# A change to a kernel

A Trainium2 kernel in raw Bass. Each change is traced through the code before it is run; then its result is given, and at the end why.

## The inputs

From the reference program:

~~~python
kernel_name = 'mk_macaron_d1_jaxref_r8_368061'
_drawn_inputs = setup_inputs
def setup_inputs(seed: int=0):
    np.random.seed(seed)
    _w = jnp.asarray
    def _L0_attn_setup():
        import jax, jax.numpy as jnp
        import numpy as np
        B, T, D = (8, 512, 128)
        def log_g(x):
            return jnp.where(x >= 0, jnp.log(jnp.maximum(x, 0) + 0.5), -jax.nn.softplus(-x))
        key = jax.random.key(seed)
        kx, kf, ki, kh = jax.random.split(key, 4)
        s = 1.0 / np.sqrt(D).astype(np.float32)
        return {'x': jax.random.normal(kx, (B, T, D), dtype=jnp.float32), 'Wf': jax.random.normal(kf, (D, D), dtype=jnp.float32) * s, 'Wi': jax.random.normal(ki, (D, D), dtype=jnp.float32) * s, 'Wh': jax.random.normal(kh, (D, D), dtype=jnp.float32) * s}
    _L0_attn_in = _L0_attn_setup()
    def _L0_ffn_setup():
        import jax, jax.numpy as jnp
        import numpy as np
        EPS = 1e-08
        def _ternary_linear(x, w):
            alpha = jnp.mean(jnp.abs(w))
            w_t = jnp.sign(w) * (jnp.abs(w) > 0.5 * alpha).astype(w.dtype)
            w_q = w + jax.lax.stop_gradient(w_t - w)
            d = x.shape[-1]
            rms = jnp.sqrt(jnp.sum(x * x, axis=-1, keepdims=True)) / jnp.sqrt(jnp.asarray(d, x.dtype))
            x_norm = x / (rms + EPS)
            return jnp.einsum('bsd,fd->bsf', x_norm, w_q)
        key = jax.random.key(seed)
        k1, k2, k3 = jax.random.split(key, 3)
        d_model, d_ff = (128, 512)
        B, S = (4, 512)
        x = jax.random.normal(k1, (B, S, d_model), dtype=jnp.float32)
        w_up = jax.random.normal(k2, (d_ff, d_model), dtype=jnp.float32) * 0.02
        w_down = jax.random.normal(k3, (d_model, d_ff), dtype=jnp.float32) * 0.02
        return {'x': x, 'w_up': w_up, 'w_down': w_down}
    _L0_ffn_in = _L0_ffn_setup()
    _d = {'L0_attn_x': _L0_attn_in['x'], 'L0_attn_Wf': _L0_attn_in['Wf'], 'L0_attn_Wi': _L0_attn_in['Wi'], 'L0_attn_Wh': _L0_attn_in['Wh'], 'L0_ffn_w_up': _L0_ffn_in['w_up'], 'L0_ffn_w_down': _L0_ffn_in['w_down']}
    _x0 = _d['L0_attn_x']
    _d['L0_attn_x'] = jax.random.normal(jax.random.fold_in(jax.random.key(seed), 1), (32, 256, 128), dtype=_x0.dtype)
    del _x0
    return _d
def setup_inputs(seed=0):
    import zlib
    import numpy as np
    out = dict(_drawn_inputs(seed))
    spreads = {}
    factors = {}
    for name, (base, spread) in spreads.items():
        noise = np.random.default_rng([zlib.crc32(name.encode()), seed]).standard_normal(out[name].shape)
        drawn = base * np.exp(spread * noise) if base else spread * noise
        out[name] = jnp.asarray(drawn.astype(out[name].dtype))
    for name, factor in factors.items():
        out[name] = (out[name] * factor).astype(out[name].dtype)
    return out
~~~

## The kernel

This version passes the check below. Parts that the changes do not touch are left out, as marked.

~~~python
from contextlib import ExitStack
import concourse.bass as bass
from concourse import mybir
F32 = mybir.dt.float32
F16 = mybir.dt.float16
BF16 = mybir.dt.bfloat16
ALU = mybir.AluOpType
ACT = mybir.ActivationFunctionType
AXIS = mybir.AxisListType
P = 128
TILES = 4
GT = TILES * P
LN_EPS = 1e-5
RMS_EPS = 1e-8
H_SPLIT = 0.5
XN_SPLIT = 4096.0
POOL_TILES = 2
BY_ACT = 4
HALF = P // 2
OFF_DIAGONAL = -float(2 ** 60)
def build_macaron(nc, x_in, w_f, w_i, w_h, w_up, w_down, x_out):
    batch, seq, d = x_in.shape
    dff = w_up.shape[0]
    chunks = dff // P
    tiles = batch * seq // P
    groups = tiles // TILES
# ... lines 27 to 29 left out
    with ExitStack() as ctx:
        def sb(name, shape, dt=F32):
            return ctx.enter_context(nc.sbuf_tensor(name, shape, dt))
        def sem(name):
            return ctx.enter_context(nc.semaphore(name))
        X = sb("X", [P, tiles, d])
        ident = sb("ident", [P, P])
        ident16 = sb("ident16", [P, P], BF16)
        off_diag = sb("off_diag", [P, TILES, HALF], BF16)
        ones = sb("ones", [P, P])
        half = sb("half", [P, TILES, 3])
        minus_half = sb("minus_half", [P, TILES])
        up_raw = sb("up_raw", [P, chunks, d])
        down_raw = sb("down_raw", [P, dff])
        gate_raw = sb("gate_raw", [P, 3, d])
        below = sb("below", [P, 2, dff])
        abs_junk = sb("abs_junk", [P, 2, dff])
        abs_sum = sb("abs_sum", [P, 2])
        limit = sb("limit", [P, 4])
        up_w = sb("up_w", [P, dff], F16)
        down_w = sb("down_w", [P, chunks, d], F16)
        down_w_half = sb("down_w_half", [P, chunks, d], F16)
        gate_w = sb("gate_w", [P, 3, d])
        st = sb("st", [P, 3, 2, TILES, 6])
        mv = [sb(f"mv{l}", [P, tiles, 4]) for l in range(3)]
        neg_mean = [sb(f"neg_mean{l}", [P, tiles]) for l in range(3)]
        shift = [None, sb("shift1", [P, tiles]), sb("shift2", [P, 2 * TILES])]
        rstd1 = sb("rstd1", [P, tiles])
        scale = [sb("scale0", [P, tiles, 2]), None, sb("scale2", [P, tiles, 2])]
# ... lines 59 to 77 left out
        T = ctx.enter_context(nc.psum_tensor("T", [P, GT], F32))
        G = ctx.enter_context(nc.psum_tensor("G", [P, TILES, P], F32))
        U01 = ctx.enter_context(nc.psum_tensor("U01", [P, 2, GT], F32))
        U23 = ctx.enter_context(nc.psum_tensor("U23", [P, 2, GT], F32))
        Y = ctx.enter_context(nc.psum_tensor("Y", [P, 2, TILES, d], F32))
        U = [U01, U23]
        Z = [[U01[:, 0, :], U01[:, 1, :], U23[:, 0, :]],
             [U23[:, 1, :], Y[:, 0].rearrange("p t d -> p (t d)"), Y[:, 1].rearrange("p t d -> p (t d)")]]
        O = G
        def z(g):
            if g == 1:
                return [Z[1][0], Z[0][0], Z[0][1]]
            return [Z[0][0], Z[1][1], Z[0][2]] if g == 2 else Z[g % 2]
        LAST = 2 * groups - 1
        scaled = cand[:, 0, :].rearrange("p (t d) -> p t d", d=d)
        def gram_of(F):
            return T[:].rearrange("p (t e) -> p t e", e=P) if F == LAST else G
        def down_tile(F, t):
            return U01[:, t // 2, t % 2 * d:(t % 2 + 1) * d] if F == LAST else Y[:, F % 2, t, :]
        total = [G[:, 0, 0:1], U23[:, 1, 0:1]]
        x_loaded = [sem(f"x_loaded{g}") for g in range(groups)]
        x_stored = sem("x_stored")
        w_up_loaded, w_down_loaded, w_gate_loaded = sem("w_up_loaded"), sem("w_down_loaded"), sem("w_gate_loaded")
        consts_set, ident_zero, floor_set = sem("consts_set"), sem("ident_zero"), sem("floor_set")
        wsum_done, wtotal_done, limit_done = sem("wsum_done"), sem("wtotal_done"), sem("limit_done")
        mask_done = sem("mask_done")
        below_done, ternary_done = sem("below_done"), sem("ternary_done")
        down_limit, below_down = sem("down_limit"), sem("below_down")
        w_turned, gate_taken = sem("w_turned"), sem("gate_taken")
        var_first, den_first, xn_first = sem("var_first"), sem("den_first"), sem("xn_first")
        stats_done = [sem(f"stats_done{l}") for l in range(3)]
        mv_done = [sem(f"mv_done{l}") for l in range(3)]
        var_set = [sem(f"var_set{l}") for l in range(3)]
        root_done = [sem(f"root_done{l}") for l in range(3)]
        den_done = [sem(f"den_done{l}") for l in range(3)]
        rstd_done = [sem(f"rstd_done{l}") for l in range(3)]
        shift_done = [None, sem("shift_done1"), sem("shift_done2")]
        xn_act_ready = sem("xn_act_ready")
        xn_ready, xt_ready, xt_taken, hi_ready = sem("xn_ready"), sem("xt_ready"), sem("xt_taken"), sem("hi_ready")
# ... lines 117 to 123 left out
        gate_ready, sig_done, cand_done = sem("gate_ready"), sem("sig_done"), sem("cand_done")
        inject_done, scan_done = sem("inject_done"), sem("scan_done")
        turned_back, rnn_added = sem("turned_back"), sem("rnn_added")
        block = ctx.enter_context(nc.Block())
        def cols(g, n=TILES):
            return slice(g * TILES, g * TILES + n)
        def rides_with(F):
            l, k = (0, F) if F < groups else (2, F - groups)
            return (l, k + 5) if k + 5 < groups else None
        def rider(l, g):
            return None if g < 5 else g - 5 if l == 0 else g - 5 + groups
        alone = [F for F in range(2 * groups) if not rides_with(F)]
        def rstd(l, c):
            return rstd1[:, c:c + 1] if l == 1 else scale[l][:, c, 0:1]
        def y_factor(F, t):
            if not rides_with(F):
                return y_scale[:, F % 4, t:t + 1]
            l, g = rides_with(F)
            return scale[l][:, g * TILES + t, 1:2]
        def y_ready(engine, F):
            if rides_with(F):
                l, g = rides_with(F)
                engine.wait_ge(rstd_done[l], g + 1)
            else:
                engine.wait_ge(y_scale_done, alone.index(F) + 1)
        def by_both(n):
            return groups + 2 <= n <= 2 * groups
        def of_ffn(F):
            return F % groups
        def diagonal_by_max(F):
            return F >= 2 * groups - 4 or F == groups - 2
        def up_within_down(F):
            return 2 * groups - 4 <= F < LAST
        @block.sync
        def _(sp):
            for g in range(groups):
                sp.dma_start(X[:, cols(g), :], x_src[:, cols(g), :]).then_inc(x_loaded[g], 16)
                if g == 1:
                    sp.dma_start(up_raw[:], w_up.rearrange("(c p) d -> p c d", p=P)).then_inc(w_up_loaded, 16)
                    sp.dma_start(down_raw[:], w_down).then_inc(w_down_loaded, 16)
                    for n, w in enumerate((w_h, w_i, w_f)):
                        sp.dma_start(gate_raw[:, n, :], w).then_inc(w_gate_loaded, 16)
            for g in range(groups - 2):
                sp.wait_ge(ffn_added, groups + g + 1)
                sp.dma_start(x_dst[:, cols(g), :], X[:, cols(g), :]).then_inc(x_stored, 16)
            sp.wait_ge(last_added, 1)
            sp.dma_start(x_dst[:, tiles - 4:tiles - 2, :], X[:, tiles - 4:tiles - 2, :]).then_inc(x_stored, 16)
            sp.wait_ge(pool_added, 1)
            sp.dma_start(x_dst[:, tiles - 8:tiles - 6, :], X[:, tiles - 8:tiles - 6, :]).then_inc(x_stored, 16)
            sp.wait_ge(rows_added, 1)
            sp.dma_start(x_dst[:, tiles - 6:tiles - 4, :], X[:, tiles - 6:tiles - 4, :]).then_inc(x_stored, 16)
            sp.wait_ge(x_stored, 16 * (groups + 2))
        @block.gpsimd
        def _(pool):
# ... lines 178 to 185 left out
            def gram_constants():
                eng.memset(ident16[:], 0.0).then_inc(ident_zero, 1)
                eng.memset(off_diag[:], OFF_DIAGONAL).then_inc(ident_zero, 1)
                pool.wait_ge(ident_zero, 3)
                eng.affine_select(out=ident16[:], in_=ident16[:], compare_op=ALU.not_equal, fill=1.0, base=0,
                                  pattern=[[-1, P]], channel_multiplier=1).then_inc(consts_set, 1)
                for n in range(2):
                    eng.affine_select(out=off_diag[:], in_=off_diag[:], compare_op=ALU.not_equal, fill=0.0, base=-n * HALF,
                                      pattern=[[0, TILES], [-1, HALF]], channel_multiplier=1).then_inc(mask_done, 1)
                    pool.wait_ge(mask_done, n + 1)
            def ln_moments(l, g):
                pool.wait_ge(mv_done[l], g + 1)
                eng.tensor_scalar(mv[l][:, cols(g), 2], mv[l][:, cols(g), 1], RMS_EPS ** 2, LN_EPS * RMS_EPS ** 2,
                                  ALU.mult, ALU.add).then_inc(var_set[l], 1)
                eng.tensor_scalar(neg_mean[l][:, cols(g)], mv[l][:, cols(g), 0], -1.0, 1.0,
                                  ALU.mult, ALU.mult).then_inc(var_set[l], 1)
            def ln_roots(l, g):
                F = rider(l, g)
                w = 2 if F is None else 3
                pool.wait_ge(var_set[l], 2 * (g if l == 0 else g + 1))
                if F is not None:
                    pool.wait_ge(ssq_done, F + 1)
                eng.tensor_tensor(root[l][:, g % 2, :, 0:w], mv[l][:, cols(g), 1:1 + w], half[:, :, 0:w],
                                  ALU.pow).then_inc(root_done[l], 1)
                pool.wait_ge(root_done[l], g + 1)
                if F is None:
                    eng.tensor_tensor(den[l][:, g % 2, :, 0], root[l][:, g % 2, :, 0], root[l][:, g % 2, :, 1],
                                      ALU.add).then_inc(den_done[l], 1)
                else:
                    pool.wait_ge(floor_set, 2)
                    eng.tensor_tensor(den[l][:, g % 2], root[l][:, g % 2, :, 0::2], root[l][:, g % 2, :, 1::2],
                                      ALU.add).then_inc(den_done[l], 1)
            def first_roots():
                pool.wait_ge(var_first, 1)
                eng.tensor_tensor(root[0][:, 0, :, 0:2], mv[0][:, cols(0), 1:3], half[:, :, 0:2], ALU.pow).then_inc(root_done[0], 1)
            def rnn_scales(g):
                pool.wait_ge(var_set[1], 2 * (g + 1))
                eng.tensor_tensor(rstd1[:, cols(g)], var_eps[:, g % 2, :], minus_half[:],
                                  ALU.pow).then_inc(rstd_done[1], 1)
                pool.wait_ge(rstd_done[1], g + 1)
                eng.tensor_tensor(shift[1][:, cols(g)], neg_mean[1][:, cols(g)], rstd1[:, cols(g)],
                                  ALU.mult).then_inc(shift_done[1], 1)
            def norm(n):
                l, g = divmod(n, groups)
                pool.wait_ge(rstd_done[l], g + 1)
                if n >= 2:
                    pool.wait_ge(xt_ready, n - 1)
                for t in range(POOL_TILES if by_both(n) else TILES):
                    c = g * TILES + t
                    m = eng.tensor_scalar(xn[:, n % 2, t, :], X[:, c, :], neg_mean[l][:, c:c + 1], rstd(l, c),
                                          ALU.add, ALU.mult)
                m.then_inc(xn_ready, 1)
            def rms_step(F):
                par = F % 2
                pool.wait_ge(ssq_done, F + 1)
                eng.tensor_tensor(rms[:, par, :], ssq[:, par, :], half[:, :, 0], ALU.pow).then_inc(rms_ready, 1)
                pool.wait_ge(rms_ready, alone.index(F) + 1)
                eng.tensor_scalar(rms_den[:, F % 4, :], rms[:, par, :], 2.0 / dff ** 0.5, 2.0 * H_SPLIT * RMS_EPS,
                                  ALU.mult, ALU.add).then_inc(rms_den_done, 1)
            def inject_step(g):
                pool.wait_ge(cand_done, g + 1)
                pool.wait_ge(sig_done, 3 * g + 2)
                if g >= 2:
                    pool.wait_ge(scan_done, g - 1)
                eng.tensor_tensor(inject[:, g % 2, :], sig_i[:, g % 2, :], cand[:, g % 2, :], ALU.mult).then_inc(inject_done, 1)
            gram_constants()
            for l in (0, 2):
                eng.memset(root[l][:, :, :, 3], 2.0 * H_SPLIT * RMS_EPS).then_inc(floor_set, 1)
            first_roots()
            ln_moments(0, 1)
            ln_roots(0, 1)
            norm(1)
            ln_moments(0, 2)
            ln_roots(0, 2)
            for g in range(2, 4):
                ln_moments(0, g + 1)
                norm(g)
                ln_roots(0, g + 1)
            norm(4)
            ln_moments(0, 5)
            ln_roots(0, 5)
            ln_moments(0, 6)
# ... lines 268 to 308 left out
                    ln_moments(2, q + 4)
            rms_step(2 * groups - 2)
            rms_step(2 * groups - 1)
            pool.wait_ge(scaled_done, 1)
            eng.tensor_tensor(X[:, tiles - 8:tiles - 6, :], X[:, tiles - 8:tiles - 6, :], scaled[:, 0:2, :], ALU.add).then_inc(pool_added, 1)
        @block.scalar
        def _(act):
            eng = nc.scalar
            act.preload_act_table(ACT.Gelu)
            def weight_sum(n):
                act.wait_ge((w_up_loaded, w_down_loaded)[n], 16)
                eng.activation(abs_junk[:, n, :], down_raw[:] if n else up_raw[:].rearrange("p c d -> p (c d)"), ACT.Abs,
                               accum_out=abs_sum[:, n:n + 1]).then_inc(wsum_done, 1)
            def high_part(F):
                n = F if F < groups else F + groups
                act.wait_ge(xt_ready, n + 1)
                if F >= 2:
                    act.wait_ge(up_ready, 2 * F - 2)
                eng.mul(xt_hi[:, F % 2, :], T[:], XN_SPLIT).then_inc(hi_ready, 1)
            def rnn_moments(g):
                act.wait_ge(mv_done[1], g + 1)
                if g >= 2:
                    act.wait_ge(rstd_done[1], g - 1)
                eng.activation(var_eps[:, g % 2, :], mv[1][:, cols(g), 1], ACT.Copy, bias=LN_EPS).then_inc(var_set[1], 1)
                eng.mul(neg_mean[1][:, cols(g)], mv[1][:, cols(g), 0], -1.0).then_inc(var_set[1], 1)
            def last_moments(g):
                act.wait_ge(mv_done[2], g + 1)
                eng.activation(mv[2][:, cols(g), 2], mv[2][:, cols(g), 1], ACT.Copy, bias=LN_EPS * RMS_EPS ** 2,
                               scale=RMS_EPS ** 2).then_inc(var_set[2], 1)
                eng.mul(neg_mean[2][:, cols(g)], mv[2][:, cols(g), 0], -1.0).then_inc(var_set[2], 1)
            def norm_tile(n, t):
                l, g = divmod(n, groups)
                act.wait_ge(shift_done[l], g + 1)
                act.wait_ge(xt_ready, n - 1)
                c = g * TILES + t
                eng.activation(xn[:, n % 2, t, :], X[:, c, :], ACT.Identity, bias=shift[l][:, c:c + 1],
                               scale=rstd(l, c)).then_inc(xn_act_ready, 1)
            def gelu(F, part):
                act.wait_ge(up_ready, 2 * F + part + 1)
                eng.activation(U[part][:], U[part][:], ACT.Gelu, scale=1.0 / XN_SPLIT).then_inc(gelu_done, 1)
            def h_high(F, part):
                act.wait_ge(gelu_done, 2 * F + part + 1)
                if F >= 2:
                    act.wait_ge(down_done, F - 1)
                eng.mul(h_hi[:, F % 2, 2 * part:2 * part + 2, :], U[part][:], H_SPLIT).then_inc(h_hi_done, 1)
            def scale_rows(F):
                y_ready(act, F)
                act.wait_ge(down_done, F + 1)
                for t in range(TILES):
                    m = eng.activation(scaled[:, t, :], down_tile(F, t), ACT.Identity, scale=y_factor(F, t))
                m.then_inc(scaled_done, 1)
            def gelu_chunk(c):
                if c == 0:
                    act.wait_ge(up_ready, 2 * LAST + 2)
                eng.activation(U[1][:, c, :], U[1][:, c, :], ACT.Gelu, scale=1.0 / XN_SPLIT).then_inc(gelu_done, 1)
            def h_high_chunk(c):
                act.wait_ge(gelu_done, 2 * LAST + 2 + c)
                eng.mul(h_hi[:, LAST % 2, 2 + c, :], U[1][:, c, :], H_SPLIT).then_inc(h_hi_done, 1)
            def copy_turned(g):
                act.wait_ge(xt_ready, groups + g + 1)
                if g >= 2:
                    act.wait_ge(gate_ready, 3 * (g - 1))
                eng.copy(xt[:, g % 2, :], T[:]).then_inc(xt_taken, 1)
            def gate(g, n):
                act.wait_ge(gate_ready, 3 * g + n + 1)
                if n == 1 and g >= 2:
                    act.wait_ge(inject_done, g - 1)
                out = (sig_h[:, g % 2, :], sig_i[:, g % 2, :], z(g)[2])[n]
                eng.activation(out, z(g)[n], ACT.Sigmoid).then_inc(sig_done, 1)
            def turned(n):
                if groups <= n < 2 * groups:
                    copy_turned(n - groups)
                elif n < 3 * groups:
                    high_part(n if n < groups else n - groups)
            def sum_squares(F):
                act.wait_ge(gram_done, F + 1)
                if not rides_with(F) and alone.index(F) >= 2:
                    act.wait_ge(rms_ready, alone.index(F) - 1)
                for t in range(TILES):
                    if rides_with(F):
                        l, g = rides_with(F)
                        m = eng.activation(square_junk[:, F % 2, t, 0:HALF], G[:, t, 0:HALF], ACT.Relu, scale=4.0 / dff,
                                           accum_out=mv[l][:, g * TILES + t, 3:4])
                    else:
                        m = eng.activation(square_junk[:, F % 2, t, 0:HALF], G[:, t, 0:HALF], ACT.Relu,
                                           accum_out=ssq[:, F % 2, t:t + 1])
                m.then_inc(ssq_done, 1)
            def ffn(F, n_next):
                gelu(F, 0)
                turned(n_next)
                h_high(F, 0)
                if F < LAST:
                    gelu(F, 1)
                    h_high(F, 1)
                else:
                    for c in range(2):
                        gelu_chunk(c)
                        h_high_chunk(c)
                if F not in (0, groups) and not diagonal_by_max(F - 1):
                    sum_squares(F - 1)
            def down_limit_step():
                eng.mul(limit[:, 3:4], total[1], -0.5 / (dff * d)).then_inc(down_limit, 1)
            def down_below():
                act.wait_ge(w_turned, 2)
                act.wait_ge(down_limit, 1)
                eng.activation(below[:, 1, :], Y[:, 1].rearrange("p t d -> p (t d)"), ACT.Sign, bias=limit[:, 3:4],
                               scale=-1.0).then_inc(below_down, 1)
                act.wait_ge(below_down, 1)
                eng.activation(below[:, 1, :], below[:, 1, :], ACT.Relu).then_inc(below_down, 1)
            weight_sum(0)
            weight_sum(1)
            act.wait_ge(wtotal_done, 2)
            down_limit_step()
            high_part(0)
            down_below()
            ffn(0, 1)
            act.wait_ge(w_turned, 3)
            eng.copy(gate_w[:], G[:, 0:3, :]).then_inc(gate_taken, 1)
            for k in range(1, groups):
                ffn(k, k + 1)
                if 11 <= k < groups - 1:
                    rnn_moments(k - 11)
            act.preload_act_table(ACT.Sigmoid)
            gate(0, 0)
            turned(groups + 1)
            gate(0, 1)
            norm_tile(groups + 2, 2)
            norm_tile(groups + 2, 3)
# ... lines 437 to 480 left out
        def _(pe):
            def weight_total(n):
                pe.wait_ge(wsum_done, n + 1)
                pe.matmul(total[n], ones[:], abs_sum[:, n:n + 1], start=True, stop=True).then_inc(wtotal_done, 1)
            def turn_first():
                for t in range(TILES):
                    pe.wait_ge(xn_first, t + 1)
                    m = pe.transpose(T[:, t * P:(t + 1) * P], xn[:, 0, t, :], ident[:])
                m.then_inc(xt_ready, 1)
            def turn(n):
                pe.wait_ge(xn_ready, n)
                if by_both(n):
                    pe.wait_ge(xn_act_ready, 2 * (n - groups - 1))
                pe.wait_ge(xt_taken, n)
                for t in range(TILES):
                    m = pe.transpose(T[:, t * P:(t + 1) * P], xn[:, n % 2, t, :], ident[:])
                m.then_inc(xt_ready, 1)
            def up(F, part):
                n = F if F < groups else F + groups
                if part == 0:
                    pe.wait_ge(xt_taken, n + 1)
                if F == 0:
                    pe.wait_ge(ternary_done, 1)
                elif F == groups:
                    pe.wait_ge(sig_done, 3 * groups - 4 + 2 * part)
                    pe.wait_ge(cand_done, groups - 1 + part)
                    if part == 1:
                        pe.wait_ge(scan_done, groups - 1)
                else:
                    pe.wait_ge(h_lo_done, 2 * F + part - 1)
                for c in range(2):
                    f0 = (2 * part + c) * P
                    pe.matmul(U[part][:, c, :], up_w[:, f0:f0 + P], xt_hi[:, F % 2, :], start=True, stop=False)
                    m = pe.matmul(U[part][:, c, :], up_w[:, f0:f0 + P], xt_lo[:, F % 2, :], start=False, stop=True)
                m.then_inc(up_ready, 1)
            def gram(F, part=None):
                pe.wait_ge(h_lo_done, 2 * F + (1 if part == 0 else 2))
                if part != 1:
                    gram_free(F)
                    mask(F)
                for t in range(TILES):
                    for c in range(chunks) if part is None else (2 * part, 2 * part + 1):
                        m = products(F, t, c, t == TILES - 1 and c == chunks - 1)
                if part != 0:
                    m.then_inc(gram_done, 1)
            def gram_free(F):
                if F == 0:
                    pe.wait_ge(consts_set, 5)
                    pe.wait_ge(mask_done, 2)
                    pe.wait_ge(gate_taken, 1)
                elif F == groups:
                    pe.wait_ge(rnn_added, groups)
                if F >= 1:
                    pe.wait_ge(ssq_done, F)
            def mask(F):
                for n in range(2):
                    pe.matmul(gram_of(F)[n * HALF:(n + 1) * HALF, :, 0:HALF], ident16[:, n * HALF:(n + 1) * HALF], off_diag[:],
                              start=True, stop=False, tile_position=(0, n * HALF))
            def products(F, t, c, last):
                for right in (h_hi, h_lo):
                    for n in range(2):
                        e = slice(t * P + n * HALF, t * P + (n + 1) * HALF)
                        m = pe.matmul(gram_of(F)[n * HALF:(n + 1) * HALF, t, 0:HALF], h_hi[:, F % 2, c, e], right[:, F % 2, c, e],
                                      start=False, stop=last and right is h_lo, tile_position=(0, n * HALF))
                return m
            def last_gram(c):
                pe.wait_ge(h_lo_done, 2 * LAST + max(c, 1))
                if c == 0:
                    mask(LAST)
                for t in range(TILES):
                    m = products(LAST, t, c, t == TILES - 1 and c == chunks - 1)
                if c == chunks - 1:
                    m.then_inc(gram_done, 1)
# ... lines 554 to 568 left out
            def gate(g, n):
# ... lines 570 to 573 left out
                elif g == 1:
# ... lines 575 to 578 left out
                    else:
                        pe.wait_ge(sig_done, 2)
                elif g == 2:
                    if n == 0:
                        pe.wait_ge(sig_done, 5)
                    elif n == 1:
                        pe.wait_ge(ffn_added, groups - 1)
                    else:
                        pe.wait_ge(scan_done, 1)
                elif g == 3:
                    if n == 0:
                        pe.wait_ge(cand_done, 2)
                    elif n == 1:
                        pe.wait_ge(sig_done, 8)
                    else:
                        pe.wait_ge(ffn_added, groups)
                elif n == 0:
                    pe.wait_ge(cand_done, g - 1)
                    pe.wait_ge(sig_done, 3 * (g - 1))
                    pe.wait_ge(scan_done, g - 1)
                pe.matmul(z(g)[n], gate_w[:, n, :], xt[:, g % 2, :], start=True, stop=True).then_inc(gate_ready, 1)
            def turn_back(g):
                pe.wait_ge(scan_done, g + 1)
                if g == 0:
                    pe.wait_ge(ssq_done, groups)
                else:
                    pe.wait_ge(rnn_added, g)
                for t in range(TILES):
                    m = pe.transpose(O[:, t, :], hidden[:, g % 2, t * P:(t + 1) * P], ident[:])
                m.then_inc(turned_back, 1)
            def keep_busy(out, n):
                for _ in range(n):
                    pe.matmul(out, ones[:], ones[:], start=True, stop=True)
            pe.wait_ge(consts_set, 4)
            keep_busy(U01[:, 0, 0:P], 8)
            pe.wait_ge(w_up_loaded, 16)
            for c in range(chunks):
                m = pe.transpose(Y[:, 0, c, :], up_raw[:, c, :], ident[:])
            m.then_inc(w_turned, 1)
            weight_total(0)
            weight_total(1)
            turn_first()
            pe.wait_ge(w_down_loaded, 16)
            for c in range(chunks):
                m = pe.transpose(Y[:, 1, c, :], down_raw[:, c * P:(c + 1) * P], ident[:])
            m.then_inc(w_turned, 1)
            pe.wait_ge(w_gate_loaded, 48)
            pe.wait_ge(limit_done, 1)
            for n in range(3):
                m = pe.transpose(G[:, n, :], gate_raw[:, n, :], ident[:])
            m.then_inc(w_turned, 1)
            up(0, 0)
            turn(1)
            pe.wait_ge(down_limit, 1)
            up(0, 1)
            keep_busy(Y[:, 0, 0, :], 8)
            for k in range(1, groups):
                up(k, 0)
                turn(k + 1)
                gram(k - 1, 0)
                up(k, 1)
                gram(k - 1, 1)
                down(k - 1)
            turn(groups + 1)
            for n in range(3):
# ... lines 644 to 651 left out
            for r in range(2, groups - 1):
# ... lines 653 to 655 left out
                if r < groups - 2:
                    turn_back(r - 1)
            gate(groups - 1, 0)
            turn(2 * groups)
            gate(groups - 1, 1)
            gate(groups - 1, 2)
            up(groups, 0)
            turn_back(groups - 3)
            up(groups, 1)
            turn(2 * groups + 1)
            turn_back(groups - 2)
            turn_back(groups - 1)
            for k in range(1, groups):
                if not up_within_down(groups + k - 1):
                    up(groups + k, 0)
                if k + 1 < groups:
                    turn(2 * groups + k + 1)
                halves = 1 < k and not up_within_down(groups + k - 1)
                if halves:
                    gram(groups + k - 1, 0)
                up(groups + k, 1)
                gram(groups + k - 1, 1 if halves else None)
                if up_within_down(groups + k):
                    down(groups + k - 1, range(0, 2))
# ... lines 680 to 685 left out
            last_gram(1)
            last_gram(2)
            down(LAST - 1, [1])
            last_gram(3)
            down(LAST - 1, [2, 3])
            down(LAST)
        @block.vector
        def _(dve):
            vec = nc.vector
            def up_limits():
                dve.wait_ge(wtotal_done, 1)
                for sign in range(2):
                    m = vec.tensor_scalar(limit[:, sign:sign + 1], total[0], (0.5 if sign == 0 else -0.5) / (dff * d), None,
                                          ALU.mult)
                m.then_inc(limit_done, 1)
            def down_limits():
                dve.wait_ge(down_limit, 1)
                vec.tensor_scalar(limit[:, 2:3], limit[:, 3:4], -1.0, None, ALU.mult).then_inc(limit_done, 1)
            def up_below():
                dve.wait_ge(w_turned, 1)
                dve.wait_ge(limit_done, 1)
                vec.tensor_scalar(below[:, 0, :], Y[:, 0].rearrange("p t d -> p (t d)"), limit[:, 1:2], None,
                                  ALU.is_lt).then_inc(below_done, 1)
            def ternary(n):
                if n:
                    dve.wait_ge(below_down, 2)
                    dve.wait_ge(limit_done, 2)
                else:
                    dve.wait_ge(below_done, 1)
                out = down_w[:].rearrange("p c d -> p (c d)") if n else up_w[:]
                vec.scalar_tensor_tensor(out=out, in0=Y[:, n].rearrange("p t d -> p (t d)"), scalar=limit[:, 2 * n:2 * n + 1],
                                         in1=below[:, n, :], op0=ALU.is_gt, op1=ALU.subtract).then_inc(ternary_done, 1)
            def stats(l, g, part=range(TILES)):
                dve.wait_ge(x_loaded[g], 16)
                for t in part:
                    m = vec.bn_stats(st[:, l, g % 2, t, :], X[:, g * TILES + t, :])
                if TILES - 1 in part:
                    m.then_inc(stats_done[l], 1)
            def mean_var(l, g):
                dve.wait_ge(stats_done[l], g + 1)
                for t in range(TILES):
                    m = vec.bn_aggr(mv[l][:, g * TILES + t, 0:2], st[:, l, g % 2, t, :])
                m.then_inc(mv_done[l], 1)
            def scales(l, g):
                dve.wait_ge(den_done[l], g if l == 0 else g + 1)
                if rider(l, g) is None:
                    vec.reciprocal(scale[l][:, cols(g), 0], den[l][:, g % 2, :, 0]).then_inc(rstd_done[l], 1)
                else:
                    vec.reciprocal(scale[l][:, cols(g), :], den[l][:, g % 2]).then_inc(rstd_done[l], 1)
            def shift_last(g):
                dve.wait_ge(rstd_done[2], g + 1)
                vec.tensor_tensor(shift[2][:, cols(g)], neg_mean[2][:, cols(g)], scale[2][:, cols(g), 0],
                                  ALU.mult).then_inc(shift_done[2], 1)
            def first_variances():
                dve.wait_ge(mv_done[0], 1)
                vec.tensor_scalar(mv[0][:, cols(0), 2], mv[0][:, cols(0), 1], RMS_EPS ** 2, LN_EPS * RMS_EPS ** 2,
                                  ALU.mult, ALU.add).then_inc(var_first, 1)
            def first_norm():
                dve.wait_ge(root_done[0], 1)
                vec.tensor_tensor(den[0][:, 0, :, 0], root[0][:, 0, :, 0], root[0][:, 0, :, 1],
                                  ALU.add).then_inc(den_first, 1)
                dve.wait_ge(den_first, 1)
                vec.reciprocal(scale[0][:, cols(0), 0], den[0][:, 0, :, 0]).then_inc(rstd_done[0], 1)
                dve.wait_ge(rstd_done[0], 1)
                for t in range(TILES):
                    vec.tensor_scalar(xn[:, 0, t, :], X[:, t, :], mv[0][:, t, 0:1], rstd(0, t),
                                      ALU.subtract, ALU.mult).then_inc(xn_first, 1)
            def low_part(F):
                dve.wait_ge(hi_ready, F + 1)
                vec.scalar_tensor_tensor(out=xt_lo[:, F % 2, :], in0=T[:], scalar=XN_SPLIT, in1=xt_hi[:, F % 2, :],
                                         op0=ALU.mult, op1=ALU.subtract).then_inc(xt_taken, 1)
            def h_low(F, part):
                dve.wait_ge(h_hi_done, 2 * F + part + 1)
                vec.scalar_tensor_tensor(out=h_lo[:, F % 2, 2 * part:2 * part + 2, :], in0=h_hi[:, F % 2, 2 * part:2 * part + 2, :],
                                         scalar=-1.0 / H_SPLIT, in1=U[part][:], op0=ALU.mult, op1=ALU.add).then_inc(h_lo_done, 1)
            def halve_down():
                dve.wait_ge(ternary_done, 2)
                vec.tensor_scalar(down_w_half[:], down_w[:], H_SPLIT, None, ALU.mult).then_inc(w_halved, 1)
            def h_low_chunk(c):
                dve.wait_ge(h_hi_done, 2 * LAST + 2 + c)
                vec.scalar_tensor_tensor(out=h_lo[:, LAST % 2, 2 + c, :], in0=h_hi[:, LAST % 2, 2 + c, :],
                                         scalar=-1.0 / H_SPLIT, in1=U[1][:, c, :], op0=ALU.mult, op1=ALU.add).then_inc(h_lo_done, 1)
            def sum_squares(F):
                dve.wait_ge(gram_done, F + 1)
                dve.wait_ge(rms_ready, alone.index(F) - 1)
                vec.tensor_reduce(ssq[:, F % 2, :], gram_of(F)[:, :, 0:HALF], AXIS.X, ALU.max).then_inc(ssq_done, 1)
            def scale_y(F):
                dve.wait_ge(rms_den_done, alone.index(F) + 1)
                vec.reciprocal(y_scale[:, F % 4, :], rms_den[:, F % 4, :]).then_inc(y_scale_done, 1)
            def add_ffn(F):
                y_ready(dve, F)
# ... lines 777 to 788 left out
            def add_scaled_rows():
                dve.wait_ge(scaled_done, 1)
                vec.tensor_tensor(X[:, tiles - 6:tiles - 4, :], scaled[:, 2:4, :], X[:, tiles - 6:tiles - 4, :],
                                  ALU.add).then_inc(rows_added, 1)
            def candidate(g):
                dve.wait_ge(sig_done, 3 * g + 1)
                if g >= 2:
                    dve.wait_ge(inject_done, g - 1)
                vec.scalar_tensor_tensor(out=cand[:, g % 2, :], in0=z(g)[0], scalar=0.5, in1=sig_h[:, g % 2, :],
                                         op0=ALU.add, op1=ALU.max).then_inc(cand_done, 1)
            def scan(g):
                dve.wait_ge(inject_done, g + 1)
                dve.wait_ge(sig_done, 3 * g + 3)
                if g >= 2:
                    dve.wait_ge(turned_back, g - 1)
                for b in range(GT // seq):
                    part = slice(b * seq, (b + 1) * seq)
                    m = vec.tensor_tensor_scan(hidden[:, g % 2, part], z(g)[2][:, part], inject[:, g % 2, part],
                                               0.5, ALU.mult, ALU.add)
                m.then_inc(scan_done, 1)
            def add_rnn(g):
                dve.wait_ge(turned_back, g + 1)
                vec.tensor_tensor(X[:, cols(g), :], O[:], X[:, cols(g), :], ALU.add).then_inc(rnn_added, 1)
            later = [(l, g, t) for l in (1, 2) for g in range(groups) for t in range(TILES)]
            def later_stats(s):
                room = 0 if s < groups - 9 else 1 if s < groups - 5 else 5 if groups - 4 <= s < groups else 4
                for _ in range(min(room, len(later))):
                    l, g, t = later.pop(0)
                    if t == 0:
                        dve.wait_ge(ffn_added if l == 1 else rnn_added, g + 1)
                    m = vec.bn_stats(st[:, l, g % 2, t, :], X[:, g * TILES + t, :])
                    if t == TILES - 1:
                        m.then_inc(stats_done[l], 1)
                        mean_var(l, g)
            def finish_ffn(E):
                if not rides_with(E):
                    scale_y(E)
                if E == LAST - 2:
                    scale_y(E + 1)
                add_ffn(E)
            stats(0, 0)
            mean_var(0, 0)
            first_variances()
            stats(0, 1)
            mean_var(0, 1)
            first_norm()
            up_limits()
            up_below()
            ternary(0)
            scales(0, 1)
            low_part(0)
            stats(0, 2)
            mean_var(0, 2)
            down_limits()
            stats(0, 3)
            mean_var(0, 3)
            ternary(1)
            low_part(1)
            scales(0, 2)
            h_low(0, 0)
            halve_down()
            h_low(0, 1)
            stats(0, 4)
            mean_var(0, 4)
            scales(0, 3)
            low_part(2)
            h_low(1, 0)
            stats(0, 5, range(3))
            h_low(1, 1)
            stats(0, 5, [3])
            mean_var(0, 5)
# ... lines 860 to 908 left out
            add_rnn(groups - 3)
            scan(groups - 1)
            h_low(groups, 0)
            low_part(groups + 1)
            scales(2, 2)
            add_rnn(groups - 2)
            h_low(groups, 1)
            add_rnn(groups - 1)
            later_stats(2 * groups)
            for q in range(1, groups):
                s, F = 2 * groups + q, groups + q
                if q == 2:
                    scales(2, q + 2)
                if F < LAST:
                    low_part(F + 1)
                if q == 1:
                    scales(2, q + 2)
                h_low(F, 0)
                if 2 < q < groups - 3:
                    scales(2, q + 3)
                if F < LAST:
                    h_low(F, 1)
                    if q == 2:
                        scales(2, q + 3)
                    if diagonal_by_max(F - 1):
                        sum_squares(F - 1)
# ... lines 935 to 944 left out
def kernel(**inputs):
# ... lines 946 to 951 left out
    for name in names:
        a = np.ascontiguousarray(inputs[name])
        arrays[f"in_{name}"] = a
        args.append(nc.dram_tensor(f"in_{name}", a.shape, mybir.dt.from_np(a.dtype), kind="ExternalInput").ap())
    out = nc.dram_tensor("out_x", arrays["in_L0_attn_x"].shape, F32, kind="ExternalOutput").ap()
# ... lines 957 to 959 left out
~~~

## The check

Each version is built for the chip and then run in the instruction-level simulator with its race detector on. The run must end, and the outputs must be finite and agree with the reference within bounds. A version can fail by a data race, a semaphore race, a deadlock, NaN or inf, wrong values, a read of memory that it has not written, or a refusal by the build. The simulator fills memory that was never written with NaN and refuses most reads of bytes that still belong to an earlier tile. The race detector takes semaphore waits and drains, with what follows from them, as order. Queue order serves between TensorE's matmuls and transposes, except in the row-tile case below; on another engine it does not order a compute instruction's write after an earlier compute instruction's read, whatever the distance. It also counts as data races, when nothing orders them, two engines on one PSUM bank and 32-partition quadrant, reads included; two matmuls from different row tiles of one tiling mode into one bank and quadrant; and two Pool instructions in which different Q7 cores both read or both write the same 16 partitions, the cores being counted from each operand's start partition. A wait on an engine's compute instruction covers its earlier compute instructions. Most reads of SBUF or PSUM bytes last written under another tensor's name are refused, padding included.

## Change 1, to the kernel above

~~~diff
--- before.py
+++ after.py
@@ -42,10 +42,10 @@
         up_raw = sb("up_raw", [P, chunks, d])
         down_raw = sb("down_raw", [P, dff])
         gate_raw = sb("gate_raw", [P, 3, d])
-        below = sb("below", [P, 2, dff])
-        abs_junk = sb("abs_junk", [P, 2, dff])
+        magnitude = sb("magnitude", [P, 2, dff])
+        signs = sb("signs", [P, 2, dff])
         abs_sum = sb("abs_sum", [P, 2])
-        limit = sb("limit", [P, 4])
+        limit = sb("limit", [P, 2])
         up_w = sb("up_w", [P, dff], F16)
         down_w = sb("down_w", [P, chunks, d], F16)
         down_w_half = sb("down_w_half", [P, chunks, d], F16)
@@ -94,15 +94,14 @@
             return T[:].rearrange("p (t e) -> p t e", e=P) if F == LAST else G
         def down_tile(F, t):
             return U01[:, t // 2, t % 2 * d:(t % 2 + 1) * d] if F == LAST else Y[:, F % 2, t, :]
-        total = [G[:, 0, 0:1], U23[:, 1, 0:1]]
+        total = [G[:, 0, 0:1], G[:, 3, 0:1]]
         x_loaded = [sem(f"x_loaded{g}") for g in range(groups)]
         x_stored = sem("x_stored")
         w_up_loaded, w_down_loaded, w_gate_loaded = sem("w_up_loaded"), sem("w_down_loaded"), sem("w_gate_loaded")
         consts_set, ident_zero, floor_set = sem("consts_set"), sem("ident_zero"), sem("floor_set")
         wsum_done, wtotal_done, limit_done = sem("wsum_done"), sem("wtotal_done"), sem("limit_done")
         mask_done = sem("mask_done")
-        below_done, ternary_done = sem("below_done"), sem("ternary_done")
-        down_limit, below_down = sem("down_limit"), sem("below_down")
+        signs_done, ternary_done = sem("signs_done"), sem("ternary_done")
         w_turned, gate_taken = sem("w_turned"), sem("gate_taken")
         var_first, den_first, xn_first = sem("var_first"), sem("den_first"), sem("xn_first")
         stats_done = [sem(f"stats_done{l}") for l in range(3)]
@@ -252,10 +251,8 @@
             for l in (0, 2):
                 eng.memset(root[l][:, :, :, 3], 2.0 * H_SPLIT * RMS_EPS).then_inc(floor_set, 1)
             first_roots()
-            ln_moments(0, 1)
             ln_roots(0, 1)
             norm(1)
-            ln_moments(0, 2)
             ln_roots(0, 2)
             for g in range(2, 4):
                 ln_moments(0, g + 1)
@@ -315,10 +312,12 @@
         def _(act):
             eng = nc.scalar
             act.preload_act_table(ACT.Gelu)
-            def weight_sum(n):
-                act.wait_ge((w_up_loaded, w_down_loaded)[n], 16)
-                eng.activation(abs_junk[:, n, :], down_raw[:] if n else up_raw[:].rearrange("p c d -> p (c d)"), ACT.Abs,
+            def weight_magnitude(n):
+                act.wait_ge(w_turned, n + 1)
+                eng.activation(magnitude[:, n, :], Y[:, n].rearrange("p t d -> p (t d)"), ACT.Abs,
                                accum_out=abs_sum[:, n:n + 1]).then_inc(wsum_done, 1)
+            def weight_signs(n):
+                eng.activation(signs[:, n, :], Y[:, n].rearrange("p t d -> p (t d)"), ACT.Sign).then_inc(signs_done, 1)
             def high_part(F):
                 n = F if F < groups else F + groups
                 act.wait_ge(xt_ready, n + 1)
@@ -406,24 +405,14 @@
                         h_high_chunk(c)
                 if F not in (0, groups) and not diagonal_by_max(F - 1):
                     sum_squares(F - 1)
-            def down_limit_step():
-                eng.mul(limit[:, 3:4], total[1], -0.5 / (dff * d)).then_inc(down_limit, 1)
-            def down_below():
-                act.wait_ge(w_turned, 2)
-                act.wait_ge(down_limit, 1)
-                eng.activation(below[:, 1, :], Y[:, 1].rearrange("p t d -> p (t d)"), ACT.Sign, bias=limit[:, 3:4],
-                               scale=-1.0).then_inc(below_down, 1)
-                act.wait_ge(below_down, 1)
-                eng.activation(below[:, 1, :], below[:, 1, :], ACT.Relu).then_inc(below_down, 1)
-            weight_sum(0)
-            weight_sum(1)
-            act.wait_ge(wtotal_done, 2)
-            down_limit_step()
+            weight_magnitude(0)
+            weight_signs(0)
             high_part(0)
-            down_below()
-            ffn(0, 1)
+            weight_magnitude(1)
+            weight_signs(1)
             act.wait_ge(w_turned, 3)
             eng.copy(gate_w[:], G[:, 0:3, :]).then_inc(gate_taken, 1)
+            ffn(0, 1)
             for k in range(1, groups):
                 ffn(k, k + 1)
                 if 11 <= k < groups - 1:
@@ -528,6 +517,7 @@
                     pe.wait_ge(consts_set, 5)
                     pe.wait_ge(mask_done, 2)
                     pe.wait_ge(gate_taken, 1)
+                    pe.wait_ge(limit_done, 2)
                 elif F == groups:
                     pe.wait_ge(rnn_added, groups)
                 if F >= 1:
@@ -610,13 +600,13 @@
                 for _ in range(n):
                     pe.matmul(out, ones[:], ones[:], start=True, stop=True)
             pe.wait_ge(consts_set, 4)
-            keep_busy(U01[:, 0, 0:P], 8)
+            keep_busy(U01[:, 0, 0:P], 13)
             pe.wait_ge(w_up_loaded, 16)
             for c in range(chunks):
                 m = pe.transpose(Y[:, 0, c, :], up_raw[:, c, :], ident[:])
             m.then_inc(w_turned, 1)
+            keep_busy(U01[:, 0, 0:P], 3)
             weight_total(0)
-            weight_total(1)
             turn_first()
             pe.wait_ge(w_down_loaded, 16)
             for c in range(chunks):
@@ -628,10 +618,10 @@
                 m = pe.transpose(G[:, n, :], gate_raw[:, n, :], ident[:])
             m.then_inc(w_turned, 1)
             up(0, 0)
+            weight_total(1)
             turn(1)
-            pe.wait_ge(down_limit, 1)
             up(0, 1)
-            keep_busy(Y[:, 0, 0, :], 8)
+            keep_busy(Y[:, 0, 0, :], 7)
             for k in range(1, groups):
                 up(k, 0)
                 turn(k + 1)
@@ -662,11 +652,14 @@
             up(groups, 0)
             turn_back(groups - 3)
             up(groups, 1)
+            turn_back(groups - 2)
             turn(2 * groups + 1)
-            turn_back(groups - 2)
+            pe.wait_ge(sig_done, 3 * groups - 1)
+            keep_busy(Y[:, 0, 0, :], 4)
+            up(groups + 1, 0)
             turn_back(groups - 1)
             for k in range(1, groups):
-                if not up_within_down(groups + k - 1):
+                if k > 1 and not up_within_down(groups + k - 1):
                     up(groups + k, 0)
                 if k + 1 < groups:
                     turn(2 * groups + k + 1)
@@ -692,29 +685,15 @@
         @block.vector
         def _(dve):
             vec = nc.vector
-            def up_limits():
-                dve.wait_ge(wtotal_done, 1)
-                for sign in range(2):
-                    m = vec.tensor_scalar(limit[:, sign:sign + 1], total[0], (0.5 if sign == 0 else -0.5) / (dff * d), None,
-                                          ALU.mult)
-                m.then_inc(limit_done, 1)
-            def down_limits():
-                dve.wait_ge(down_limit, 1)
-                vec.tensor_scalar(limit[:, 2:3], limit[:, 3:4], -1.0, None, ALU.mult).then_inc(limit_done, 1)
-            def up_below():
-                dve.wait_ge(w_turned, 1)
-                dve.wait_ge(limit_done, 1)
-                vec.tensor_scalar(below[:, 0, :], Y[:, 0].rearrange("p t d -> p (t d)"), limit[:, 1:2], None,
-                                  ALU.is_lt).then_inc(below_done, 1)
+            def weight_limit(n):
+                dve.wait_ge(wtotal_done, n + 1)
+                vec.tensor_scalar(limit[:, n:n + 1], total[n], 0.5 / (dff * d), None, ALU.mult).then_inc(limit_done, 1)
             def ternary(n):
-                if n:
-                    dve.wait_ge(below_down, 2)
-                    dve.wait_ge(limit_done, 2)
-                else:
-                    dve.wait_ge(below_done, 1)
+                dve.wait_ge(signs_done, n + 1)
+                dve.wait_ge(limit_done, n + 1)
                 out = down_w[:].rearrange("p c d -> p (c d)") if n else up_w[:]
-                vec.scalar_tensor_tensor(out=out, in0=Y[:, n].rearrange("p t d -> p (t d)"), scalar=limit[:, 2 * n:2 * n + 1],
-                                         in1=below[:, n, :], op0=ALU.is_gt, op1=ALU.subtract).then_inc(ternary_done, 1)
+                vec.scalar_tensor_tensor(out=out, in0=magnitude[:, n, :], scalar=limit[:, n:n + 1], in1=signs[:, n, :],
+                                         op0=ALU.is_gt, op1=ALU.mult).then_inc(ternary_done, 1)
             def stats(l, g, part=range(TILES)):
                 dve.wait_ge(x_loaded[g], 16)
                 for t in part:
@@ -740,6 +719,11 @@
                 dve.wait_ge(mv_done[0], 1)
                 vec.tensor_scalar(mv[0][:, cols(0), 2], mv[0][:, cols(0), 1], RMS_EPS ** 2, LN_EPS * RMS_EPS ** 2,
                                   ALU.mult, ALU.add).then_inc(var_first, 1)
+            def early_moments(g):
+                dve.wait_ge(mv_done[0], g + 1)
+                vec.tensor_scalar(mv[0][:, cols(g), 2], mv[0][:, cols(g), 1], RMS_EPS ** 2, LN_EPS * RMS_EPS ** 2,
+                                  ALU.mult, ALU.add).then_inc(var_set[0], 1)
+                vec.tensor_scalar(neg_mean[0][:, cols(g)], mv[0][:, cols(g), 0], -1.0, None, ALU.mult).then_inc(var_set[0], 1)
             def first_norm():
                 dve.wait_ge(root_done[0], 1)
                 vec.tensor_tensor(den[0][:, 0, :, 0], root[0][:, 0, :, 0], root[0][:, 0, :, 1],
@@ -831,23 +815,24 @@
             first_variances()
             stats(0, 1)
             mean_var(0, 1)
+            early_moments(1)
             first_norm()
-            up_limits()
-            up_below()
+            weight_limit(0)
             ternary(0)
             scales(0, 1)
             low_part(0)
             stats(0, 2)
             mean_var(0, 2)
-            down_limits()
+            early_moments(2)
+            weight_limit(1)
             stats(0, 3)
             mean_var(0, 3)
-            ternary(1)
             low_part(1)
             scales(0, 2)
             h_low(0, 0)
+            ternary(1)
+            h_low(0, 1)
             halve_down()
-            h_low(0, 1)
             stats(0, 4)
             mean_var(0, 4)
             scales(0, 3)
@@ -915,14 +900,13 @@
             h_low(groups, 1)
             add_rnn(groups - 1)
             later_stats(2 * groups)
+            scales(2, 3)
             for q in range(1, groups):
                 s, F = 2 * groups + q, groups + q
                 if q == 2:
                     scales(2, q + 2)
                 if F < LAST:
                     low_part(F + 1)
-                if q == 1:
-                    scales(2, q + 2)
                 h_low(F, 0)
                 if 2 < q < groups - 3:
                     scales(2, q + 3)
~~~

### Trace

**Step 1. Hunks in order.** From the input shape: tiles = 64, groups = 16, LAST = 31.
- `below`, `abs_junk` become `magnitude`, `signs`, same shape; `limit` shrinks to [P, 2].
- `total[1]` moves from `U23[:, 1, 0:1]` to `G[:, 3, 0:1]`. `signs_done` replaces three semaphores.
- Pool: `ln_moments(0, 1)` and `(0, 2)` are removed.
- ScalarE: `weight_magnitude` and `weight_signs` read `Y[:, n]` after `w_turned`. The opening order changes, and the `gate_w` copy moves before `ffn(0, 1)`.
- TensorE: `gram_free(0)` gains `limit_done >= 2`; `keep_busy` counts change; `weight_total(1)` moves after `up(0, 0)`; the `down_limit` wait goes.
- TensorE tail: `turn_back(14)` moves before `turn(33)`; a new wait `sig_done >= 47`, a new `keep_busy(Y[:, 0, 0, :], 4)`, and `up(17, 0)` before `turn_back(15)`.
- VectorE: `weight_limit`, new `ternary`, `early_moments`, a new opening order, and `scales(2, 3)` moved ahead of the q loop.

**Step 2. Bank G in the opening.** `G` is [P, 4, 128] fp32, 2048 bytes per partition, one bank. `total[1]` now lies in it, on all 128 partitions. The accesses are:
- TensorE writes `total[0]`; VectorE reads it in `weight_limit(0)` after `wtotal_done >= 1`.
- TensorE transposes into `G[:, 0:3, :]` after `limit_done >= 1`; `w_turned` becomes 3.
- ScalarE: `act.wait_ge(w_turned, 3)`, then `eng.copy(gate_w[:], G[:, 0:3, :]).then_inc(gate_taken, 1)`.
- TensorE `weight_total(1)` writes `G[:, 3, 0:1]` after `up(0, 0)`.
- VectorE `weight_limit(1)` reads `G[:, 3, 0:1]` after `wtotal_done >= 2`.

The first three hand-overs are closed by the waits quoted.

**Step 3. Is `weight_total(1)` ordered with the `gate_w` copy?** The TensorE waits between the gate transposes and that matmul are `xt_taken >= 1`, `ternary_done >= 1` and `wsum_done >= 2`.
- `wsum_done = 2` comes from `weight_magnitude(1)`. The ScalarE order is magnitude(1), signs(1), copy, so the wait covers instructions up to magnitude(1) and not the copy two places later.
- `xt_taken = 1` comes from `low_part(0)`, which waits `hi_ready >= 1` from `high_part(0)`, earlier still on ScalarE.
- `ternary_done = 1` follows `signs_done >= 1`, from `weight_signs(0)`.
- In the other direction, the copy waits only `w_turned >= 3`, raised by the last gate transpose, before `weight_total(1)`. The old `act.wait_ge(wtotal_done, 2)` is removed.
- `gate_taken` is first awaited in `gram_free(0)`, later on TensorE.

The bytes differ (0 to 1535 against 1536 to 1539), but the Trainium skill, "PSUM — Partial Sum Buffer", states that two engines on one bank and quadrant collide even at disjoint columns. Neither access is ordered before the other: a PSUM bank race, and no schedule supplies the missing edge.

**Step 4. `weight_limit(1)` against the same copy.** On VectorE it follows `low_part(0)`, `stats(0, 2)`, `early_moments(2)`, and waits `wtotal_done >= 2`. Its knowledge of ScalarE ends at magnitude(1). `low_part(1)`, whose `hi_ready >= 2` comes from inside `ffn(0, 1)` and so after the copy, stands later. A VectorE read and a ScalarE read of bank G are therefore unordered, which the check also counts. This is a second race on that bank.

**Step 5. Does a deadlock come before these accesses?** Run of the opening:
- TensorE turns the up weights, `w_turned = 1`; ScalarE magnitude(0), `wsum_done = 1`, signs(0); TensorE `weight_total(0)`.
- VectorE `first_norm` needs `root_done[0] >= 1` from Pool `first_roots`, which needs `var_first`, raised earlier on VectorE. `xn_first` reaches 4 and `turn_first` gives `xt_ready = 1`.
- `weight_limit(0)` gives `limit_done = 1`, `ternary(0)` gives `ternary_done = 1`.
- `scales(0, 1)` waits `den_done[0] >= 1` from `ln_roots(0, 1)`, which waits `var_set[0] >= 2`, supplied by `early_moments(1)`.
- `high_part(0)`, `low_part(0)`: `xt_taken = 1`. The down transposes give `w_turned = 2`, the gate transposes 3.
- `up(0, 0)` runs, then `weight_total(1)`; ScalarE reaches the copy.

Both racing instructions are reached.

**Step 6. `var_set[0]` with two producing engines.** VectorE gives counts 1 to 4, Pool the rest. `ln_roots(0, 1)` waits 2 and `ln_roots(0, 2)` waits 4. Pool's first own increment, in `ln_moments(0, 3)`, stands after that wait for 4, so the counts keep one order. `norm(1)` reads `neg_mean[0]` after the wait for 2 on Pool. The removed waits `mv_done[0] >= 2, 3` are covered, since `var_set[0]` follows `mean_var` on VectorE through the wait in `early_moments`. This one closes.

**Step 7. Values and operands of the ternary.** The old form is (w > limit) − (w < −limit); the new is (|w| > limit) · sign(w), the same value. The sum of magnitudes over the transposed weights equals the old total after the `ones` matmul. `magnitude[:, n]` is written before `signs[:, n]` on ScalarE, so `signs_done >= n + 1` covers both. Both tensor inputs are SBUF from partition 0. `limit[:, n]` is read after `limit_done >= n + 1`. The operands are legal and written before use.

**Step 8. Bank `Y[:, 0]` and the opening `keep_busy`.** ScalarE last reads it in signs(0). `up(0, 0)` waits `ternary_done >= 1`, which follows `signs_done >= 1`, so `keep_busy(Y[:, 0, 0, :], 7)` is ordered. For `Y[:, 1]`, `weight_total(1)` covers magnitude(1), and `gram_free(0)` with `gate_taken >= 1` covers signs(1) before any `down`. `mask(0)` into G now follows both the copy and `limit_done >= 2`.

**Step 9. `ternary(1)` later on VectorE.** It precedes `h_low(0, 1)` and `halve_down`, which waits `ternary_done >= 2`. The waits of `down` are left out.

**Step 10. Tail.** `z(15)` is `Z[1]`: `U23[:, 1]`, `Y[:, 0]`, `Y[:, 1]`. The sigmoid `gate(15, 1)` reads `Y[:, 0]` and is increment 3·15 + 2 = 47, matching the new wait before `keep_busy`. `up(17, 0)` waits `xt_taken >= 34` and `h_lo_done >= 33`, from `low_part(17)` and `h_low(16, 0)`. In the printed VectorE order both come before `add_rnn(14)` and `add_rnn(15)`, so `turn_back(15)` standing later forms no printed cycle. The ScalarE and Pool lines for this stretch, including `ln_roots(2, 3)` needed by `scales(2, 3)`, are left out.

**Step 11. Weighing.** The forecast is a data race. First is the TensorE write of `G[:, 3, 0:1]` against the ScalarE read of `G[:, 0:3, :]` in the same bank (step 3), certain on every schedule and met in the opening. The VectorE read of `total[1]` against that copy (step 4) comes second. Any fault in the tail would be met much later.

Verdict before the run: it fails with a data race (chance of passing: 3 in 100).

### Result

The version failed with a data race.

~~~text
PsumBankConflict: PSUM bank conflict (core 0): PE WRITE(G) and the earlier Activation READ(G) both use PSUM bank 1, partitions 0-31, and nothing orders them: the earlier instruction is Activation instruction #6 and engine PE is only synchronized with Activation instructions through #4.
Prior Instruction I-806 : ACT TensorCopy wait:S[w_turned]>=3 out=[dt.float32@gate_w_set:[[384, 128], [1, 384]]] in=[dt.float32@G_set:[[512, 128], [1, 384]]]  update:S[gate_taken]++1
Current Instruction I-1736 :  PE Matmult wait:S[wsum_done]>=2 out=[dt.float32@G_set+384:[[512, 128], [1, 1]]] in=[dt.float32@abs_sum_set+1:[[2, 128], [1, 1]], dt.float32@ones_set:[[128, 128], [1, 128]]] start_tensor_calc=True stop_tensor_calc=True tile_size=(128, 128) tile_position=(0, 0)  update:S[wtotal_done]++1
Prior Instruction Traceback:
  File
~~~

## Trying a fix

Step 3 found this fault: the PE write `G_set+384`, waiting only `wsum_done>=2`, is `weight_total(1)`, and Activation #6 is the `gate_w` copy, while PE knows Activation only through #4. `gate_taken >= 1` must precede that matmul; through `wtotal_done` it also closes step 4.

~~~diff
--- before.py
+++ after.py
@@ -619,4 +619,5 @@
             m.then_inc(w_turned, 1)
             up(0, 0)
+            pe.wait_ge(gate_taken, 1)
             weight_total(1)
             turn(1)
~~~

The copy's completion now precedes `weight_total(1)`, and `wtotal_done >= 2` carries that order to `weight_limit(1)`. The copy needs `w_turned` at 3, raised before `up(0, 0)`, and stands before `ffn(0, 1)`, so the new wait makes no cycle. No count or allocation changes. The remaining risk is the reordered tail, where the ScalarE and Pool lines around `scales(2, 3)` and the early `up(17, 0)` are left out; its printed waits are consistent. Chance of passing: 86 in 100.

The patched version passed the check.

The run confirms that `pe.wait_ge(gate_taken, 1)` orders the matmul after the copy, and that the unprinted tail hid no fault that this check reports; the patched version was not run on a chip. The patch cures the fault. It gives up the overlap of `weight_total(1)`, and of `turn(1)` behind it, with the copy. Putting the copy and its wait ahead of `weight_magnitude(1)` would also serve (not run).

## Why change 1 failed

The rule comes from the Trainium skill, "PSUM — Partial Sum Buffer": two engines on one bank and quadrant collide even at disjoint columns. In the original kernel the copy was safe because `total[1]` lay in `U23` and the next TensorE write to `G` waited `gate_taken >= 1`.

A chip is exposed too: if the two accesses overlap in time, that page gives status 1004 and, in most cases, wrong data for the reader, here `gate_w` (not run).

The trace in hindsight. Step 3 decided it. The race of step 4, `weight_limit(1)` against the copy, follows from the code, but the run stopped before reporting it. Steps 9 and 10 rested on left-out lines (`down`, the ScalarE and Pool tail, `ln_roots(2, 3)`). The patched version keeps that ordering of `ternary(1)`, the tail and `scales(2, 3)`, which settles those doubts for the simulator only.

To carry over. When a PSUM result moves into a bank that other accesses use, list every engine's access to that bank and check that waits, directly or through other instructions, order each pair from different engines that shares a 32-partition quadrant, reads against reads included. Count which instruction of the other engine each wait reaches, since a wait on an engine's compute instruction covers that instruction and its earlier compute instructions, not later ones.
